# A change to a kernel

A Trainium2 kernel in raw Bass. Each change is traced through the code before it is run; then its result is given, and at the end why.

## The kernel

This version passes the check below. Parts that the changes do not touch are left out, as marked.

~~~python
import concourse.bass as bass
from concourse import mybir
from contextlib import ExitStack
F32 = mybir.dt.float32
F32R = mybir.dt.float32r
BF16 = mybir.dt.bfloat16
ALU = mybir.AluOpType
ACT = mybir.ActivationFunctionType
P = 128
EPS = 1e-5
ROPE_BASE = 10000.0
MASKED = -1.0e30
class Steps:
    def __init__(self, sem, per_round):
        self.sem, self.per_round, self.n = sem, per_round, 0
# ... lines 16 to 28 left out
class NormedChunks:
    def __init__(self, nc, ctx, tag, x, ident, N):
        _, self.TILES, self.C = x.shape
        self.x, self.ident, self.N = x, ident, N
        self.TPC = N // P
        self.KT = self.C // P
        TPC, C, KT = self.TPC, self.C, self.KT
        def sb(name, shape, dt):
            return ctx.enter_context(nc.sbuf_tensor(f"{tag}_{name}", shape, dt))
        def sem(name):
            return ctx.enter_context(nc.semaphore(f"{tag}_{name}"))
# ... lines 40 to 55 left out
        self.hi_ready = sem("xt_hi_ready")
        self.lo_ready = sem("xt_lo_ready")
# ... lines 58 to 79 left out
    def transpose(self, pe, c):
        pe.wait_ge(self.xn_ready, c + 1)
        for t in range(self.TPC):
            for k in range(self.KT):
                last = pe.transpose(self.xt_ps[:, k, t * P:(t + 1) * P], self.xn[:, t, k * P:(k + 1) * P],
                                    self.ident[:])
        last.then_inc(self.xt_done, 1)
# ... lines 87 to 96 left out
def ffn_phase(nc, tag, x, weights, ident, weights_ready, x_ready, out_rows):
    _, TILES, C = x.shape
    KT = C // P
    wg, wu, wd = weights
    BLKS = wd[0].shape[1]
    J = 4
    N = 512
    TPC = N // P
    CHUNKS = TILES // TPC
    assert BLKS == 2 and CHUNKS >= 3
    with ExitStack() as ctx:
        def sb(name, shape, dt):
            return ctx.enter_context(nc.sbuf_tensor(f"{tag}_{name}", shape, dt))
        def pb(name, shape, dt=F32):
            return ctx.enter_context(nc.psum_tensor(f"{tag}_{name}", shape, dt))
        def sem(name):
            return ctx.enter_context(nc.semaphore(f"{tag}_{name}"))
# ... lines 114 to 135 left out
        hi_ready = sem("hi_ready")
        lo_ready = sem("lo_ready")
        hs_free = sem("hs_free")
        y_done = sem("y_done")
        y_added = sem("y_added")
        stored = sem("stored")
        block = ctx.enter_context(nc.Block())
# ... lines 143 to 221 left out
        def _(dve):
            step = Steps(dve_step, per_round=BLKS * 10)
# ... lines 224 to 247 left out
            def add_down(c):
                dve.wait_ge(y_done, c + 1)
                rows = x[:, bass.ds(c * TPC, TPC), :].rearrange("p t c -> p (t c)")
# ... lines 251 to 277 left out
        def _(pool):
            def low_parts(c, blk):
                pool.wait_ge(hs_free, c * BLKS + blk + 1)
                for j in range(J):
                    pool.wait_ge(hi_ready, (c * BLKS + blk) * J + j + 1)
                    pool.tensor_tensor(hs_lo[:, blk, j, :], hs[:, j, :], hs_hi[:, blk, j, :].bitcast(F32),
                                       ALU.subtract).then_inc(lo_ready, 1)
            normed.exponents(pool)
            normed.inverse_deviation(pool, 0)
            with pool.Fori(0, CHUNKS - 1) as c:
                normed.inverse_deviation(pool, c + 1)
                low_parts(c, 0)
                low_parts(c, 1)
            low_parts(CHUNKS - 1, 0)
            low_parts(CHUNKS - 1, 1)
        @block.sync
        def _(sp):
            if out_rows is not None:
                with sp.Fori(0, CHUNKS) as c:
                    sp.wait_ge(y_added, c + 1)
                    sp.dma_start(out_rows[:, bass.ds(c * TPC, TPC), :],
                                 x[:, bass.ds(c * TPC, TPC), :]).then_inc(stored, 16)
                sp.wait_ge(stored, CHUNKS * 16)
            else:
                sp.wait_ge(y_added, CHUNKS)
def qkv_phase(nc, x, ident, wqkv, bias_cols, bv_row, cos_t, sin_t, q_rows, k_rows, v):
    w_hi, w_lo = wqkv
    N = 512
    B_T = x.shape[1] * P
    CHUNKS = B_T // N
    QM = 2
    UNITS = QM + 1
    _, KVH, _, HD = v.shape
    KV = KVH * HD
    with ExitStack() as ctx:
        def sb(name, shape, dt):
            return ctx.enter_context(nc.sbuf_tensor(f"qkv_{name}", shape, dt))
        def pb(name, shape, dt=F32):
            return ctx.enter_context(nc.psum_tensor(f"qkv_{name}", shape, dt))
        def sem(name):
            return ctx.enter_context(nc.semaphore(f"qkv_{name}"))
        normed = NormedChunks(nc, ctx, "qkv", x, ident, N)
        TPC, KT = normed.TPC, normed.KT
        biases = sb("biases", [P, 2 * UNITS], F32)
        bv = sb("bv", [P, KV], F32)
# ... lines 323 to 328 left out
        parts = sb("parts", [P, UNITS, 3, N], BF16)
# ... lines 330 to 335 left out
        turned_ready = sem("turned_ready")
        hi_ready = sem("hi_ready")
        rest_ready = sem("rest_ready")
        mid_ready = sem("mid_ready")
# ... lines 340 to 346 stand in the diff
            def units(c, first=False):
                normed.wait_split(pe, c)
                for u in range(UNITS):
                    if not (first and u < 2):
# ... lines 351 to 360 left out
            def values(c):
                pe.wait_ge(v_ready, c)
                col = 2 * UNITS * P
                for t in range(TPC):
                    rows = slice(t * P, (t + 1) * P)
# ... lines 366 to 378 left out
                values(c)
        @block.scalar
        def _(act):
            def part(c, u, i):
# ... lines 383 to 389 stand in the diff
                    act.activation(parts[:, u, 1, :], rest[:, u, :], ACT.Copy).then_inc(mid_ready, 1)
            with act.Fori(0, CHUNKS) as c:
                normed.high_parts(act, c)
                for u, i in ((0, 0), (1, 0), (0, 1), (2, 0), (1, 1), (2, 1)):
                    part(c, u, i)
        @block.vector
        def _(dve):
            def turn(c, u):
                n = c * UNITS + u
                dve.wait_ge(qk_done, n + 1)
                tokens = bass.ds(c * N, N)
                dve.scalar_tensor_tensor(out=by_cos[:, u, :], in0=qk_ps[u % 2][0][:], scalar=biases[:, 2 * u:2 * u + 1],
                                         in1=cos[:, tokens], op0=ALU.add, op1=ALU.mult)
                dve.scalar_tensor_tensor(out=by_sin[:, u, :], in0=qk_ps[u % 2][1][:],
                                         scalar=biases[:, 2 * u + 1:2 * u + 2], in1=sin[:, tokens],
                                         op0=ALU.add, op1=ALU.mult).then_inc(by_ready, 1)
            def lo_part(c, u):
                dve.wait_ge(mid_ready, c * UNITS + u + 1)
                dve.tensor_tensor(parts[:, u, 2, :], rest[:, u, :], parts[:, u, 1, :], ALU.subtract).then_inc(lo_ready, 1)
# ... lines 409 to 435 left out
        def _(pool):
            def add_turned(c, u):
                pool.wait_ge(by_ready, c * UNITS + u + 1)
                pool.tensor_tensor(turned[:, u, :], by_cos[:, u, :], by_sin[:, u, :], ALU.add).then_inc(turned_ready, 1)
            def leave_rest(c, u):
                pool.wait_ge(hi_ready, c * UNITS + u + 1)
                pool.tensor_tensor(rest[:, u, :], turned[:, u, :], parts[:, u, 0, :], ALU.subtract).then_inc(rest_ready, 1)
# ... lines 443 to 455 left out
            chunk(CHUNKS - 1, last=True)
        @block.sync
        def _(sp):
            sp.dma_start(biases[:], bias_cols).then_inc(tables_loaded, 16)
# ... lines 460 to 481 stand in the diff
    HEADS = q_rows.shape[0] // HD
    KVH = k_rows.shape[0] // HD
    B = q_rows.shape[2] // T
    GROUPS = B * KVH
    QPK = HEADS // KVH
    KB = T // P
# ... lines 488 to 496 stand in the diff
    CHUNK_FIRST = [[q for q, _, _ in S_UNITS].index(qc) for qc in range(QC)]
    CHUNK_LAST = [first - 1 for first in CHUNK_FIRST[1:]] + [SU - 1]
    M_UNITS = [(t, h, kc, min(N, (t + 1) * P - kc * N)) for t in range(KB) for kc in range(t // TPC + 1)
# ... lines 500 to 522 stand in the diff
        def pb(name, shape, dt=F32):
# ... lines 524 to 550 stand in the diff
        bo_loaded = sem("bo_loaded")
        v_staged = sem("v_staged")
        m_done = sem("m_done")
        m_taken = sem("m_taken")
        max_step = sem("max_step")
        shift_ready = sem("shift_ready")
        t_done = sem("t_done")
        shift_t_ready = sem("shift_t_ready")
        s_done = sem("s_done")
        exp_done = sem("exp_done")
# ... lines 561 to 566 stand in the diff
        def after(r, e):
            return (r, 1) if e == 0 else (r + 1, 0)
# ... lines 569 to 606 stand in the diff
                qc, kb, q0 = S_UNITS[u]
                n = g * SU + u
                if u == 0:
                    pe.wait_ge(v_staged, g + 1)
                if u in CHUNK_FIRST:
                    pe.wait_ge(o_taken, QC * g + qc)
                pe.wait_ge(exp_done, 2 * n + 2)
# ... lines 614 to 667 stand in the diff
                g = 2 * r + e
                step.n = (3 + 4) * e + 3 * qc
                dve.wait_ge(m_taken, g * MU + (MU if qc else MU_HALF))
                top = max_a[:, :, qc * TPC:(qc + 1) * TPC].rearrange("p h t -> p t h")
                if qc:
                    step.mark(dve.tensor_tensor(max_ab[:], top, max_b[:].rearrange("p h t -> p t h"), ALU.max))
                    dve.wait_ge(max_step, step.value(r))
                    top = max_ab[:]
                step.mark(dve.tensor_scalar(shift[qc][:, :, :, 0], top, -1.0, None, ALU.mult))
                dve.wait_ge(max_step, step.value(r))
                step.mark(dve.scalar_tensor_tensor(out=left[:], in0=top, scalar=-1.0, in1=shift[qc][:, :, :, 0],
                                                   op0=ALU.mult, op1=ALU.subtract))
                dve.wait_ge(max_step, step.value(r))
                step.mark(dve.tensor_copy(shift[qc][:, :, :, 1], left[:]))
                dve.wait_ge(max_step, step.value(r))
                dve.tensor_tensor(shift[qc][:, :, :, 2], left[:], shift[qc][:, :, :, 1], ALU.subtract)\
                   .then_inc(shift_ready, 1)
            def group(r, e):
                for m in range(MU):
                    m_unit(r, e, m)
# ... lines 688 to 693 stand in the diff
                group(r, 1)
        @block.scalar
        def _(act):
            def exponentials(r, e, u):
                g = 2 * r + e
                n = g * SU + u
                _, _, q0 = S_UNITS[u]
# ... lines 701 to 732 stand in the diff
            group(ROUNDS - 1, 0)
            group(ROUNDS - 1, 1, last=True)
        @block.gpsimd
        def _(pool):
            def mask(r, e, u):
# ... lines 738 to 744 stand in the diff
                g = 2 * r + e
                pool.tensor_copy(vs[e][:, :, 0:HD], v.rearrange("p h (b k) d -> p (h b k) d", b=B)
                                 [:, bass.ds(g * KB, KB), :]).then_inc(v_staged, 1)
            def add_bias(r, e):
                tile = x[:, bass.ds(2 * r + e, 1), :].rearrange("p a c -> p (a c)")
# ... lines 750 to 756 stand in the diff
                    if u == DIAGONAL[TPC - 1]:
                        add_bias(r, e)
            pool.memset(causal[:], 0.0).then_inc(masks_ready, 1)
            pool.wait_ge(masks_ready, 1)
            pool.affine_select(out=causal[:, N - P:], in_=causal[:, N - P:], compare_op=ALU.is_ge, fill=MASKED, base=0,
                               pattern=[[-1, P]], channel_multiplier=1).then_inc(masks_ready, 1)
            for e in range(2):
                pool.memset(sk[e][:], 1.0).then_inc(ones_ready, 1)
            for e in range(2):
                pool.memset(vs[e][:], 0.0).then_inc(ones_ready, 1)
            pool.wait_ge(ones_ready, 4)
            for e in range(2):
                pool.memset(vs[e][:, :, HD:HD + 1], 1.0).then_inc(ones_ready, 1)
# ... lines 770 to 772 left out
            with pool.Fori(0, ROUNDS - 1) as r:
                group(r, 0)
                group(r, 1)
            group(ROUNDS - 1, 0)
# ... lines 777 to 835 stand in the diff
        def pb(name, shape):
            return [ctx.enter_context(nc.psum_tensor(f"out_{name}{e}", shape, F32)) for e in range(2)]
        def sem(name):
            return ctx.enter_context(nc.semaphore(f"out_{name}"))
        sums = sb("sums", [P, KVH, P], F32)
        inverse = sb("inverse", [P, KVH * HPK, 1], F32)
        attn = sb("attn", [P, KVH * HPK, HD], F32)
        at_hi = sb("at_hi", [P, KT, P], F32R)
        at_lo = sb("at_lo", [P, KT, P], F32R)
# ... lines 845 to 851 stand in the diff
        at_done = sem("at_done")
        hi_ready = sem("hi_ready")
        lo_ready = sem("lo_ready")
        y_done = sem("y_done")
        y_added = sem("y_added")
        block = ctx.enter_context(nc.Block())
        ROUNDS = TILES // 2
# ... lines 859 to 902 stand in the diff
                        last = pe.matmul(y_ps[e][:], hs[:, k, :], ws[:, k, :], start=(i == 0), stop=(i == 3 * KT - 1))
                        i += 1
                last.then_inc(y_done, 1)
# ... lines 906 to 937 stand in the diff
        loaded = [ctx.enter_context(nc.semaphore(f"raw_loaded{n}")) for n in range(len(splits))]
        hi_done = ctx.enter_context(nc.semaphore("w_hi_done"))
        lo_done = ctx.enter_context(nc.semaphore("w_lo_done"))
        block = ctx.enter_context(nc.Block())
        pieces = [(n, read(raw), hi, lo) for n, (raw, (_, _, ps)) in enumerate(zip(raws, splits)) for read, hi, lo in ps]
        @block.sync
        def _(sp):
            sp.dma_start(x[:], x_rows).then_inc(x_loaded, 16)
            for raw, (rows, _, _), sem in zip(raws, splits, loaded):
                sp.dma_start(raw[:], rows).then_inc(sem, 16)
        @block.gpsimd
        def _(pool):
            make_identity(pool, ident, ident_ready)
            pool.wait_ge(ident_ready, 2)
            pool.tensor_copy(ident_bf[:], ident[:]).then_inc(ident_ready, 1)
        @block.scalar
        def _(act):
            for n, src, hi, _ in pieces:
                act.wait_ge(loaded[n], 16)
                act.activation(hi, src, ACT.Copy).then_inc(hi_done, 1)
        @block.vector
        def _(dve):
            for i, (n, src, hi, lo) in enumerate(pieces):
                dve.wait_ge(hi_done, i + 1)
                dve.tensor_tensor(lo, src, hi.bitcast(F32), ALU.subtract).then_inc(lo_done, 1)
# ... lines 963 to 969 stand in the diff
    KT, BLKS, J = C // P, HID // 512, 4
    KV = bv.shape[0]
    KVH = KV // HD
    with ExitStack() as ctx:
        def sb(name, shape, dt, on=ctx):
            return on.enter_context(nc.sbuf_tensor(name, shape, dt))
        def sem(name):
            return ctx.enter_context(nc.semaphore(name))
        x = sb("x", [P, TILES, C], F32)
        ident = sb("ident", [P, P], F32)
        ident_bf = sb("ident_bf", [P, P], BF16)
        parts = ("hi", "lo")
# ... lines 982 to 993 stand in the diff
                     w[0][:, k, b], w[1][:, k, b]) for b in range(BLKS) for k in range(KT)]
        def whole(w):
            return [(lambda raw: raw[:], w[0][:], w[1][:])]
        splits = [(w_gate.rearrange("(k p) n -> p k n", p=P), [P, KT, HID], by_blocks(wg)),
                  (w_up.rearrange("(k p) n -> p k n", p=P), [P, KT, HID], by_blocks(wu)),
                  (w_down.rearrange("(b p j) c -> p b j c", p=P, j=J), [P, BLKS, J, C], whole(wd)),
                  (w_qkv.rearrange("(k p) n -> p k n", p=P), [P, KT, w_qkv.shape[1]], whole(wqkv)),
# ... lines 1001 to 1012 stand in the diff
    inverse = (1.0 / np.float32(ROPE_BASE) ** (np.arange(0, HD, 2, dtype=np.float32) / np.float32(HD))).astype(np.float32)
    angles = np.outer(np.arange(T, dtype=np.float32), inverse).astype(np.float32)
    cos = np.repeat(np.cos(angles), 2, axis=1).T
# ... lines 1016 to 1020 left out
def kernel(**inputs):
# ... lines 1022 to 1026 left out
    B, T, C = x.shape
    HD = 8
    wq, wk, bq, bk = a["attn_Wq"], a["attn_Wk"], a["attn_bq"], a["attn_bk"]
    tiles = [wq[:, :P], wq[:, P:], np.concatenate([wk, wk], axis=1)]
    w_qkv = np.concatenate([w for t in tiles for w in (t, swapped(t))] + [a["attn_Wv"]], axis=1)
    b_tiles = [bq[:P], bq[P:], np.concatenate([bk, bk])]
    bias_cols = np.stack([b for t in b_tiles for b in (t, swapped(t))], axis=1)
    cos_t, sin_t = rope_tables(T, B, HD)
# ... lines 1035 to 1044 left out
~~~

## The check

Each version is built for the chip and then run in the instruction-level simulator with its race detector on. The run must end, and the outputs must be finite and agree with the reference within bounds. A version can fail by a data race, a semaphore race, a deadlock, NaN or inf, wrong values, a read of memory that it has not written, or a refusal by the build. The simulator fills memory that was never written with NaN and refuses most reads of bytes that still belong to an earlier tile.

## Change 1, to the kernel above

~~~diff
--- before.py
+++ after.py
@@ -340,7 +340,7 @@
         lo_ready = sem("lo_ready")
         v_ready = sem("v_ready")
         stored = [sem(f"stored{u}") for u in range(UNITS)]
-        Q_DMAS, K_DMAS = 3, 4
+        PARTS = 3
         block = ctx.enter_context(nc.Block())
         @block.tensor
         def _(pe):
@@ -383,7 +383,7 @@
                 n = c * UNITS + u
                 if i == 0:
                     act.wait_ge(turned_ready, n + 1)
-                    act.wait_ge(stored[u], 16 * (Q_DMAS if u < QM else K_DMAS) * c)
+                    act.wait_ge(stored[u], 16 * PARTS * c)
                     act.activation(parts[:, u, 0, :], turned[:, u, :], ACT.Copy).then_inc(hi_ready, 1)
                 else:
                     act.wait_ge(rest_ready, n + 1)
@@ -460,22 +460,20 @@
             sp.dma_start(bv[:], bv_row.partition_broadcast(P)).then_inc(tables_loaded, 16)
             sp.dma_start(cos[:], cos_t).then_inc(tables_loaded, 16)
             sp.dma_start(sin[:], sin_t).then_inc(tables_loaded, 16)
-            q_places = ((0, 1, 3),), ((3, 1, 2),), ((5, 1, 1),)
-            k_places = ((0, 3, 2), (5, 1, 1)), ((1, 3, 2),), ((2, 1, 1),)
             with sp.Fori(0, CHUNKS) as c:
                 tokens = bass.ds(c * N, N)
                 for u in range(UNITS):
-                    rows = q_rows[u * P:(u + 1) * P] if u < QM else k_rows
                     for part, ready in enumerate((hi_ready, mid_ready, lo_ready)):
+                        rows = (q_rows[u * P:(u + 1) * P, PARTS * part:PARTS * (part + 1), tokens] if u < QM
+                                else k_rows[:, part::PARTS, tokens])
+                        src = parts[:rows.shape[0], u, part, :]
                         sp.wait_ge(ready, c * UNITS + u + 1)
-                        for r0, step, times in (q_places if u < QM else k_places)[part]:
-                            src = parts[:rows.shape[0], u, part, :]
-                            sp.dma_start(rows[:, r0:r0 + step * (times - 1) + 1:step, tokens],
-                                         src[:, None, :].to_broadcast([rows.shape[0], times, N])).then_inc(stored[u], 16)
+                        sp.dma_start(rows, src[:, None, :].to_broadcast([rows.shape[0], PARTS, N]))\
+                          .then_inc(stored[u], 16)
             for u in range(UNITS):
-                sp.wait_ge(stored[u], 16 * (Q_DMAS if u < QM else K_DMAS) * CHUNKS)
+                sp.wait_ge(stored[u], 16 * PARTS * CHUNKS)
             sp.wait_ge(v_ready, CHUNKS)
-def attention_phase(nc, q_rows, k_rows, v, heads_out, ident_bf, x, bo_row, T, HD):
+def attention_phase(nc, q_rows, k_rows, v, sum_tiles, ident_bf, x, bo_row, T, HD):
     SPLIT = q_rows.shape[1]
     ROWS = SPLIT * HD
     SHIFT = 3
@@ -488,9 +486,8 @@
     N = 512
     QC = T // N
     TPC = N // P
-    HALF = P // 2
     SCALE = 1.0 / float(HD) ** 0.5
-    assert QPK == 4 and QC == 2 and GROUPS % 2 == 0 and ROWS + SHIFT <= HALF
+    assert QPK == 4 and QC == 2 and GROUPS % 2 == 0 and ROWS + SHIFT <= P
     S_UNITS = [(qc, kb, max(0, kb * P - qc * N)) for qc in range(QC) for kb in range(TPC * (qc + 1))]
     SU = len(S_UNITS)
     DIAGONAL = [u for u, (qc, kb, _) in enumerate(S_UNITS) if kb >= TPC * qc]
@@ -500,23 +497,31 @@
                for h in range(QPK)]
     MU = len(M_UNITS)
     MU_HALF = TPC * QPK
-    SLOTS = 4
-    M_AT = [[[] for _ in range(SLOTS)] for _ in range(SU)]
-    total = sum(N - q0 for _, _, q0 in S_UNITS)
+    AHEAD = 2
+    SHARES = (1 / 4, 1 / 4, 1 / 2)
+    width = [N - q0 for _, _, q0 in S_UNITS]
+    work = [width[u] + width[(u + AHEAD) % SU] for u in range(SU)]
     m_total = sum(n for *_, n in M_UNITS)
+    M_AT = [[[] for _ in SHARES] for _ in range(SU)]
     done = upto = 0
-    ahead = list(range(MU))
-    for u, (_, _, q0) in enumerate(S_UNITS):
-        for slot in range(SLOTS):
-            upto += (N - q0) / SLOTS
-            while ahead and done < m_total * upto / total:
-                m = ahead.pop(0)
+    left_over = list(range(MU))
+    order = [*range(SU - AHEAD, SU), *range(SU - AHEAD)]
+    for u in order:
+        for slot, share in enumerate(SHARES):
+            upto += work[u] * share
+            while left_over and done < m_total * upto / sum(work):
+                m = left_over.pop(0)
                 done += M_UNITS[m][3]
-                M_AT[u][slot].append(m)
-    M_AT[-1][-1] += ahead
-    SHIFT_SECOND = 0
-    SHIFT_FIRST = next(u for u in range(SU) if any(m >= MU_HALF for slot in M_AT[u] for m in slot)) + 1
-    assert SHIFT_SECOND < SHIFT_FIRST < SU - 1
+                M_AT[u][slot].append((1 + (u >= SU - AHEAD), m))
+    M_AT[SU - AHEAD - 1][-1] += [(1, m) for m in left_over]
+    SHIFT_AT = [next(u for u in order if any(m >= MU_HALF for slot in M_AT[u] for _, m in slot)) + 1, SU - AHEAD]
+    assert 0 < SHIFT_AT[0] < SU - AHEAD
+    M_BANKS = 3
+    M_FIRST = sum(len(slot) for u in order[:AHEAD] for slot in M_AT[u])
+    LENT = [M_FIRST + sum(len(slot) for units in M_AT[:SHIFT_AT[0]] for slot in units)
+            + sum(map(len, M_AT[SHIFT_AT[0]][:2])), sum(map(len, M_AT[SHIFT_AT[1]][:2]))]
+    LENT_START = [MU_HALF + QPK, M_FIRST - 1]
+    assert MU % M_BANKS == 0 and SU % (AHEAD + 1) == 0 and MU_HALF < LENT[0] < MU
     with ExitStack() as ctx:
         def sb(name, shape, dt):
             return ctx.enter_context(nc.sbuf_tensor(f"att_{name}", shape, dt))
@@ -524,27 +529,29 @@
             return ctx.enter_context(nc.psum_tensor(f"att_{name}", shape, dt))
         def sem(name):
             return ctx.enter_context(nc.semaphore(f"att_{name}"))
-        mq = [sb(f"mq{e}", [P, QPK // 2, T], BF16) for e in range(2)]
+        mq = [sb(f"mq{e}", [P, QPK, T], BF16) for e in range(2)]
         mk = [sb(f"mk{e}", [P, T], BF16) for e in range(2)]
-        sq = [sb(f"sq{e}", [P, QPK // 2, T], BF16) for e in range(2)]
+        sq = [sb(f"sq{e}", [P, QPK, T], BF16) for e in range(2)]
         sk = [sb(f"sk{e}", [P, T], BF16) for e in range(2)]
         vs = [sb(f"vs{e}", [P, KB, 32], F32) for e in range(2)]
-        probs = [sb(f"probs{e}", [P, QPK, N], F32) for e in range(2)]
+        probs = [sb(f"probs{i}", [P, QPK, N], F32) for i in range(AHEAD + 1)]
         causal = sb("causal", [P, N], F32)
-        scratch = [sb(f"scratch{i}", [P, N], BF16) for i in range(2)]
+        scratch = [sb(f"scratch{i}", [P, N], BF16) for i in range(M_BANKS)]
         max_a = sb("max_a", [P, QPK, KB], F32)
         max_b = sb("max_b", [P, QPK, TPC], F32)
         max_ab = sb("max_ab", [P, TPC, QPK], F32)
         left = sb("left", [P, TPC, QPK], F32)
         shift = [sb(f"shift{i}", [P, TPC, QPK, SHIFT], BF16) for i in range(QC)]
         shift_t = [sb(f"shift_t{i}", [QPK * SHIFT, N], BF16) for i in range(QC)]
+        sums = [sb(f"sums{qc}", [P, N], F32) for qc in range(QC)]
         bo = sb("bo", [P, x.shape[2]], F32)
         s_ps = [pb(f"s_ps{i}", [P, 2, N]) for i in range(2)]
-        m_ps = [pb(f"m_ps{i}", [P, N]) for i in range(2)]
+        m_ps = [pb(f"m_ps{i}", [P, N]) for i in range(M_BANKS)]
         o_ps = pb("o_ps", [P, N])
-        t_ps = pb("t_ps", [QPK * SHIFT, N], BF16)
+        t_ps = [ps[:QPK * SHIFT, :N // 2].bitcast(BF16) for ps in m_ps]
         masks_ready = sem("masks_ready")
         ones_ready = sem("ones_ready")
+        zeros_ready = sem("zeros_ready")
         m_loaded = [sem(f"m_loaded{e}") for e in range(2)]
         s_loaded = [sem(f"s_loaded{e}") for e in range(2)]
         shift_loaded = [sem(f"shift_loaded{i}") for i in range(QC)]
@@ -561,6 +568,7 @@
         masked = sem("masked")
         pv_done = sem("pv_done")
         o_taken = sem("o_taken")
+        sums_stored = [sem(f"sums_stored{qc}") for qc in range(QC)]
         passed = sem("passed")
         x_biased = sem("x_biased")
         block = ctx.enter_context(nc.Block())
@@ -569,38 +577,39 @@
         ROUNDS = GROUPS // 2
         @block.tensor
         def _(pe):
-            def m_unit(r, e, m):
+            def m_unit(r, e, m, lent=None):
                 g = 2 * r + e
                 t, h, kc, n = M_UNITS[m]
+                if lent is not None:
+                    pe.wait_ge(shift_t_ready, lent + 1)
                 if m == 0:
-                    pe.wait_ge(m_loaded[e], 16 * 4 * (r + 1))
-                if not (isinstance(g, int) and g * MU + m < 2):
-                    pe.wait_ge(m_taken, g * MU + m - 1)
-                rows = slice(HALF * (h % 2), HALF * (h % 2) + ROWS)
-                pe.matmul(m_ps[m % 2][:, :n], mq[e][rows, h // 2, t * P:(t + 1) * P],
-                          mk[e][rows, kc * N:kc * N + n], start=True, stop=True).then_inc(m_done, 1)
-            def transpose_shift(r, e, qc):
+                    pe.wait_ge(m_loaded[e], 16 * 2 * (r + 1))
+                if not (isinstance(g, int) and g * MU + m < M_BANKS):
+                    pe.wait_ge(m_taken, g * MU + m - M_BANKS + 1)
+                pe.matmul(m_ps[m % M_BANKS][:, :n], mq[e][:, h, t * P:(t + 1) * P], mk[e][:, kc * N:kc * N + n], start=True, stop=True).then_inc(m_done, 1)
+            def transpose_shift(r, e, qc, g1, m):
                 n = QC * (2 * r + e) + qc
                 pe.wait_ge(shift_ready, n + 1)
-                pe.wait_ge(shift_t_ready, n)
+                taken = g1 * MU + m - M_BANKS + 1
+                pe.wait_ge(m_taken, min(taken, GROUPS * MU) if isinstance(g1, int) else taken)
                 for t in range(TPC):
-                    last = pe.transpose(t_ps[:, t * P:(t + 1) * P],
+                    last = pe.transpose(t_ps[m % M_BANKS][:, t * P:(t + 1) * P],
                                         shift[qc][:, t, :, :].rearrange("p h s -> p (h s)"), ident_bf[:])
                 last.then_inc(t_done, 1)
+                return n
             def s_unit(r, e, u, pair):
                 g = 2 * r + e
                 n = g * SU + u
                 qc, kb, q0 = S_UNITS[u]
                 if pair == 0 and u == 0:
-                    pe.wait_ge(s_loaded[e], 16 * 4 * (r + 1))
+                    pe.wait_ge(s_loaded[e], 16 * 2 * (r + 1))
                 if pair == 0 and u in CHUNK_FIRST:
                     pe.wait_ge(shift_loaded[qc], 16 * QPK * (g + 1))
                 if not (isinstance(n, int) and n == 0):
                     pe.wait_ge(exp_done, 2 * n + pair - 1)
                 for half in range(2):
-                    rows = slice(HALF * half, HALF * half + ROWS + SHIFT)
-                    last = pe.matmul(s_ps[pair][:, half, q0:], sk[e][rows, kb * P:(kb + 1) * P],
-                                     sq[e][rows, pair, qc * N + q0:(qc + 1) * N], start=True, stop=True)
+                    last = pe.matmul(s_ps[pair][:, half, q0:], sk[e][:, kb * P:(kb + 1) * P],
+                                     sq[e][:, 2 * pair + half, qc * N + q0:(qc + 1) * N], start=True, stop=True)
                 last.then_inc(s_done, 1)
             def value_unit(r, e, u):
                 g = 2 * r + e
@@ -614,54 +623,58 @@
                 if u in DIAGONAL:
                     pe.wait_ge(masked, g * len(DIAGONAL) + DIAGONAL.index(u) + 1)
                 for h in range(QPK):
-                    last = pe.matmul(o_ps[32 * h:32 * (h + 1), q0:], vs[e][:, kb, :], probs[u % 2][:, h, q0:],
+                    last = pe.matmul(o_ps[32 * h:32 * (h + 1), q0:], vs[e][:, kb, :], probs[u % len(probs)][:, h, q0:],
                                      start=(u in CHUNK_FIRST), stop=(u in CHUNK_LAST))
                 last.then_inc(pv_done, 1)
-            def group(r, e, last=False):
+            def group(r, e, groups_left=GROUPS):
                 r1, e1 = after(r, e)
+                lent = None
                 for u in range(SU):
-                    def maxima(slot):
-                        if not last:
-                            for m in M_AT[u][slot]:
-                                m_unit(r1, e1, m)
-                    ru, eu, nu = (r, e, u + 1) if u < SU - 1 else (r1, e1, 0)
-                    ahead = u < SU - 1 or not last
-                    if ahead:
-                        s_unit(ru, eu, nu, 0)
-                    maxima(0)
-                    if ahead:
-                        s_unit(ru, eu, nu, 1)
-                    maxima(1)
-                    if u == SHIFT_SECOND:
-                        transpose_shift(r, e, 1)
-                    if u == SHIFT_FIRST and not last:
-                        transpose_shift(r1, e1, 0)
-                    maxima(2)
-                    value_unit(r, e, u)
-                    maxima(3)
-            pe.sem_inc(pv_done, 2)
+                    for slot in range(3):
+                        if slot < 2 and u + AHEAD < SU:
+                            s_unit(r, e, u + AHEAD, slot)
+                        elif slot < 2 and groups_left:
+                            s_unit(r1, e1, u + AHEAD - SU, slot)
+                        if slot == 2:
+                            if u == SHIFT_AT[0] and groups_left:
+                                lent = transpose_shift(r1, e1, 0, 2 * r1 + e1, LENT[0])
+                            if u == SHIFT_AT[1] and groups_left:
+                                lent = transpose_shift(r1, e1, 1, 2 * r1 + e1 + 1, LENT[1])
+                            value_unit(r, e, u)
+                        for ahead, m in M_AT[u][slot]:
+                            if ahead <= groups_left:
+                                m_unit(*((r1, e1) if ahead == 1 else (r + 1, e)), m, lent)
+                                lent = None
+            pe.sem_inc(pv_done, len(probs))
+            lent = None
             for m in range(MU):
-                m_unit(0, 0, m)
-                if m == MU_HALF + QPK:
-                    transpose_shift(0, 0, 0)
-            s_unit(0, 0, 0, 0)
-            s_unit(0, 0, 0, 1)
+                if m == LENT_START[0]:
+                    lent = transpose_shift(0, 0, 0, 0, m)
+                m_unit(0, 0, m, lent)
+                lent = None
+            for m in range(M_FIRST):
+                if m == M_FIRST - 1:
+                    lent = transpose_shift(0, 0, 1, 1, m)
+                m_unit(0, 1, m, lent)
+            for u in range(AHEAD):
+                s_unit(0, 0, u, 0)
+                s_unit(0, 0, u, 1)
             with pe.Fori(0, ROUNDS - 1) as r:
                 group(r, 0)
                 group(r, 1)
-            group(ROUNDS - 1, 0)
-            group(ROUNDS - 1, 1, last=True)
+            group(ROUNDS - 1, 0, groups_left=1)
+            group(ROUNDS - 1, 1, groups_left=0)
         @block.vector
         def _(dve):
             def m_unit(r, e, m):
                 t, h, kc, n = M_UNITS[m]
                 wait_apart(dve, m_done, (2 * r + e) * MU + m + 1, passed)
                 if kc == t // TPC:
-                    dve.tensor_tensor_reduce(out=scratch[m % 2][:, :n], in0=m_ps[m % 2][:, :n], in1=causal[:, N - n:],
+                    dve.tensor_tensor_reduce(out=scratch[m % M_BANKS][:, :n], in0=m_ps[m % M_BANKS][:, :n], in1=causal[:, N - n:],
                                              scale=1.0, scalar=-3.0e38, op0=ALU.add, op1=ALU.max,
                                              accum_out=max_a[:, h, t:t + 1]).then_inc(m_taken, 1)
                 else:
-                    dve.tensor_reduce(max_b[:, h, t - TPC:t - TPC + 1], m_ps[m % 2][:, :n], mybir.AxisListType.X,
+                    dve.tensor_reduce(max_b[:, h, t - TPC:t - TPC + 1], m_ps[m % M_BANKS][:, :n], mybir.AxisListType.X,
                                       ALU.max).then_inc(m_taken, 1)
             step = Steps(max_step, per_round=2 * (3 + 4))
             def split_maxima(r, e, qc):
@@ -688,6 +701,8 @@
                     if m == MU_HALF - 1:
                         split_maxima(r, e, 0)
                 split_maxima(r, e, 1)
+            for tile in (*mq, *mk, *sq):
+                dve.memset(tile[:], 0.0).then_inc(zeros_ready, 1)
             dve.wait_ge(masks_ready, 2)
             with dve.Fori(0, ROUNDS) as r:
                 group(r, 0)
@@ -701,32 +716,40 @@
                 act.wait_ge(pv_done, n + 1)
                 for pair in range(2):
                     act.wait_ge(s_done, 2 * n + pair + 1)
-                    act.activation(probs[u % 2][:, 2 * pair:2 * pair + 2, q0:], s_ps[pair][:, :, q0:], ACT.Exp,
+                    act.activation(probs[u % len(probs)][:, 2 * pair:2 * pair + 2, q0:], s_ps[pair][:, :, q0:], ACT.Exp,
                                    scale=SCALE).then_inc(exp_done, 1)
-            def take_shift(r, e, qc):
+            def take_shift(r, e, qc, m):
                 g = 2 * r + e
                 act.wait_ge(t_done, QC * g + qc + 1)
                 act.wait_ge(shift_loaded[qc], 16 * QPK * g)
-                act.activation(shift_t[qc][:], t_ps[:], ACT.Copy).then_inc(shift_t_ready, 1)
+                act.activation(shift_t[qc][:], t_ps[m % M_BANKS], ACT.Copy).then_inc(shift_t_ready, 1)
             def take_sums(r, e, qc):
                 g = 2 * r + e
-                act.wait_ge(pv_done, g * SU + CHUNK_LAST[qc] + 1 + 2)
-                act.activation(heads_out[:, bass.ds(g * T + qc * N, N)], o_ps[:], ACT.Copy).then_inc(o_taken, 1)
+                act.wait_ge(pv_done, g * SU + CHUNK_LAST[qc] + 1 + len(probs))
+                act.wait_ge(sums_stored[qc], 16 * g)
+                act.activation(sums[qc][:], o_ps[:], ACT.Copy).then_inc(o_taken, 1)
+            def store_sums(r, e, qc):
+                act.wait_ge(o_taken, QC * (2 * r + e) + qc + 1)
+                tile = e * KB + qc * TPC
+                act.dma_start(sum_tiles[tile:tile + TPC, :, bass.ds(r, 1), :].rearrange("t p a n -> p t (a n)"),
+                              sums[qc][:].rearrange("p (t n) -> p t n", n=P)).then_inc(sums_stored[qc], 16)
             def group(r, e, last=False):
                 r1, e1 = after(r, e)
                 for u in range(SU):
-                    if u < SU - 1:
-                        exponentials(r, e, u + 1)
+                    if u + AHEAD < SU:
+                        exponentials(r, e, u + AHEAD)
                     elif not last:
-                        exponentials(r1, e1, 0)
-                    if u == SHIFT_SECOND:
-                        take_shift(r, e, 1)
-                    if u == SHIFT_FIRST and not last:
-                        take_shift(r1, e1, 0)
+                        exponentials(r1, e1, u + AHEAD - SU)
+                    if u in SHIFT_AT and not last:
+                        qc = SHIFT_AT.index(u)
+                        take_shift(r1, e1, qc, LENT[qc])
                     if u in CHUNK_LAST:
                         take_sums(r, e, CHUNK_LAST.index(u))
-            take_shift(0, 0, 0)
-            exponentials(0, 0, 0)
+                        store_sums(r, e, CHUNK_LAST.index(u))
+            for qc in range(QC):
+                take_shift(0, 0, qc, LENT_START[qc])
+            for u in range(AHEAD):
+                exponentials(0, 0, u)
             with act.Fori(0, ROUNDS - 1) as r:
                 group(r, 0)
                 group(r, 1)
@@ -738,7 +761,7 @@
                 g = 2 * r + e
                 _, _, q0 = S_UNITS[u]
                 wait_apart(pool, exp_done, 2 * (g * SU + u) + 2, passed)
-                blk = probs[u % 2][:, :, q0:q0 + P]
+                blk = probs[u % len(probs)][:, :, q0:q0 + P]
                 pool.affine_select(out=blk, in_=blk, compare_op=ALU.is_ge, fill=0.0, base=0,
                                    pattern=[[0, QPK], [1, P]], channel_multiplier=-1).then_inc(masked, 1)
             def stage_values(r, e):
@@ -750,7 +773,7 @@
                 pool.tensor_tensor(tile, tile, bo[:], ALU.add).then_inc(x_biased, 1)
             def group(r, e, last=False):
                 if not last:
-                    pool.wait_ge(pv_done, (2 * r + e) * SU + 2)
+                    pool.wait_ge(pv_done, (2 * r + e) * SU + len(probs))
                     stage_values(*after(r, e))
                 for u in DIAGONAL:
                     mask(r, e, u)
@@ -777,59 +800,61 @@
             group(ROUNDS - 1, 1, last=True)
         @block.sync
         def _(sp):
-            q_groups = q_rows.rearrange("(g i j d) r t -> g j (d r) i t", i=QPK // 2, j=2, d=HD)
+            q_groups = q_rows.rearrange("(g i d) r t -> g (d r) i t", i=QPK, d=HD)
             k_groups = k_rows.rearrange("(g d) r t -> g (d r) t", d=HD)
+            LOADS = 2
             def load_m(r, e):
                 tokens = slice(e * T, (e + 1) * T)
-                for half in range(2):
-                    rows = slice(HALF * half, HALF * half + ROWS)
-                    sp.dma_start(mq[e][rows], q_groups[bass.ds(r, 1), half, :, :, tokens]
-                                 .rearrange("g r i t -> r (g i) t")).then_inc(m_loaded[e], 16)
-                    sp.dma_start(mk[e][rows], k_groups[bass.ds(r, 1), :, tokens]
-                                 .rearrange("g r t -> r (g t)")).then_inc(m_loaded[e], 16)
+                sp.dma_start(mq[e][:ROWS], q_groups[bass.ds(r, 1), :, :, tokens]
+                             .rearrange("g r i t -> r (g i) t")).then_inc(m_loaded[e], 16)
+                sp.dma_start(mk[e][:ROWS], k_groups[bass.ds(r, 1), :, tokens]
+                             .rearrange("g r t -> r (g t)")).then_inc(m_loaded[e], 16)
             def copy_s(r, e):
-                sp.wait_ge(m_loaded[e], 16 * 4 * (r + 1))
-                for half in range(2):
-                    rows = slice(HALF * half, HALF * half + ROWS)
-                    sp.dma_start(sq[e][rows], mq[e][rows]).then_inc(s_loaded[e], 16)
-                    sp.dma_start(sk[e][rows], mk[e][rows]).then_inc(s_loaded[e], 16)
+                sp.wait_ge(m_loaded[e], 16 * LOADS * (r + 1))
+                sp.dma_start(sq[e][:ROWS], mq[e][:ROWS]).then_inc(s_loaded[e], 16)
+                sp.dma_start(sk[e][:ROWS], mk[e][:ROWS]).then_inc(s_loaded[e], 16)
             def load_shift(r, e, qc):
                 sp.wait_ge(shift_t_ready, QC * (2 * r + e) + qc + 1)
                 for h in range(QPK):
-                    row = HALF * (h % 2) + ROWS
-                    sp.dma_start(sq[e][row:row + SHIFT, h // 2, qc * N:(qc + 1) * N],
+                    sp.dma_start(sq[e][ROWS:ROWS + SHIFT, h, qc * N:(qc + 1) * N],
                                  shift_t[qc][h * SHIFT:(h + 1) * SHIFT, :]).then_inc(shift_loaded[qc], 16)
+            def next_m(r, e):
+                sp.wait_ge(s_loaded[e], 16 * LOADS * (r + 1))
+                sp.wait_ge(m_done, MU * (2 * r + e + 1))
+                load_m(r + 1, e)
             def group(r, e, loads=True, last=False):
-                g = 2 * r + e
                 r1, e1 = after(r, e)
-                load_shift(r, e, 1)
                 if not last:
-                    sp.wait_ge(s_done, 2 * SU * g)
+                    sp.wait_ge(s_done, 2 * SU * (2 * r + e))
                     copy_s(r1, e1)
+                    load_shift(r1, e1, 0)
+                    load_shift(r1, e1, 1)
                 if loads:
-                    sp.wait_ge(s_loaded[e], 16 * 4 * (r + 1))
-                    sp.wait_ge(m_done, MU * (g + 1))
-                    load_m(r + 1, e)
-                if not last:
-                    load_shift(r1, e1, 0)
+                    next_m(r1, e1)
             sp.dma_start(bo[:], bo_row.partition_broadcast(P)).then_inc(bo_loaded, 16)
+            sp.wait_ge(zeros_ready, 6)
             load_m(0, 0)
             load_m(0, 1)
             sp.wait_ge(ones_ready, 2)
             copy_s(0, 0)
             load_shift(0, 0, 0)
-            with sp.Fori(0, ROUNDS - 1) as r:
+            load_shift(0, 0, 1)
+            next_m(0, 0)
+            with sp.Fori(0, ROUNDS - 2) as r:
                 group(r, 0)
                 group(r, 1)
+            group(ROUNDS - 2, 0)
+            group(ROUNDS - 2, 1, loads=False)
             group(ROUNDS - 1, 0, loads=False)
             group(ROUNDS - 1, 1, loads=False, last=True)
-            sp.wait_ge(o_taken, QC * GROUPS)
+            for qc in range(QC):
+                sp.wait_ge(sums_stored[qc], 16 * GROUPS)
             sp.wait_ge(x_biased, GROUPS)
-def output_phase(nc, heads_out, wo, ident, x, KVH, HD):
+def output_phase(nc, sum_tiles, wo, ident, x, HD):
     _, TILES, C = x.shape
     KT = C // P
+    KVH = sum_tiles.shape[2]
     HPK = C // HD // KVH
-    tiles = heads_out.rearrange("p (h n) -> p h n", h=KVH)
     with ExitStack() as ctx:
         def sb(name, shape, dt):
             return [ctx.enter_context(nc.sbuf_tensor(f"out_{name}{e}", shape, dt)) for e in range(2)]
@@ -845,7 +870,7 @@
         sums_ps = pb("sums_ps", [P, KVH, P])
         at_ps = pb("at_ps", [P, KT, P])
         y_ps = pb("y_ps", [P, C])
-        staged = sem("staged")
+        loaded = [sem(f"loaded{e}") for e in range(2)]
         sums_done = sem("sums_done")
         inverse_ready = sem("inverse_ready")
         attn_ready = sem("attn_ready")
@@ -859,44 +884,46 @@
         def skewed(engine, steps):
             S = len(steps) - 1
             FIRST = (S + 3) // 2
-            def tile(n, e, low=0, high=len(steps)):
+            def tile(r, n, low=0, high=len(steps)):
                 for k in range(low, high):
-                    steps[k](n - k, (e - k) % 2)
+                    steps[k](r + (n - k) // 2, (n - k) % 2)
             for n in range(2 * FIRST):
-                tile(n, n % 2, high=min(n, S) + 1)
+                tile(0, n, high=min(n, S) + 1)
             with engine.Fori(FIRST, ROUNDS) as r:
-                tile(2 * r, 0)
-                tile(2 * r + 1, 1)
-            for n in range(TILES, TILES + S):
-                tile(n, n % 2, low=n - TILES + 1)
-        def before(engine, signal, n):
-            if not (isinstance(n, int) and n < 2):
-                engine.wait_ge(signal, n - 1)
-        @block.gpsimd
-        def _(pool):
-            def stage(n, e):
-                before(pool, sums_done, n)
-                pool.tensor_copy(sums[e][:], tiles[:, :, bass.ds(n * P, P)]).then_inc(staged, 1)
-            skewed(pool, [stage])
+                tile(r, 0)
+                tile(r, 1)
+            for n in range(S):
+                tile(ROUNDS, n, low=n + 1)
+        def before(engine, signal, r, e):
+            if not (isinstance(r, int) and r < 1):
+                engine.wait_ge(signal, 2 * r + e - 1)
+        @block.sync
+        def _(sp):
+            def load(r, e):
+                before(sp, sums_done, r, e)
+                sp.dma_start(sums[e][:], sum_tiles[bass.ds(2 * r + e, 1)].rearrange("a p h n -> p (a h) n"))\
+                  .then_inc(loaded[e], 16)
+            skewed(sp, [load])
+            sp.wait_ge(y_added, TILES)
         @block.tensor
         def _(pe):
-            def transpose_sums(n, e):
-                pe.wait_ge(staged, n + 1)
-                before(pe, attn_ready, n)
+            def transpose_sums(r, e):
+                pe.wait_ge(loaded[e], 16 * (r + 1))
+                before(pe, attn_ready, r, e)
                 for h in range(KVH):
                     last = pe.transpose(sums_ps[e][:, h, :], sums[e][:, h, :], ident[:])
                 last.then_inc(sums_done, 1)
-            def transpose_attn(n, e):
-                pe.wait_ge(attn_ready, n + 1)
-                before(pe, lo_ready, n)
+            def transpose_attn(r, e):
+                pe.wait_ge(attn_ready, 2 * r + e + 1)
+                before(pe, lo_ready, r, e)
                 flat = attn[e][:].rearrange("p h d -> p (h d)")
                 for k in range(KT):
                     last = pe.transpose(at_ps[e][:, k, :], flat[:, k * P:(k + 1) * P], ident[:])
                 last.then_inc(at_done, 1)
-            def project(n, e):
-                pe.wait_ge(hi_ready, n + 1)
-                pe.wait_ge(lo_ready, n + 1)
-                before(pe, y_added, n)
+            def project(r, e):
+                pe.wait_ge(hi_ready, 2 * r + e + 1)
+                pe.wait_ge(lo_ready, 2 * r + e + 1)
+                before(pe, y_added, r, e)
                 i = 0
                 for k in range(KT):
                     for hs, ws in ((at_hi[e], wo[0]), (at_hi[e], wo[1]), (at_lo[e], wo[0])):
@@ -906,32 +933,29 @@
             skewed(pe, [transpose_sums, transpose_attn, project])
         @block.scalar
         def _(act):
-            def high_part(n, e):
-                act.wait_ge(at_done, n + 1)
-                before(act, y_done, n)
+            def high_part(r, e):
+                act.wait_ge(at_done, 2 * r + e + 1)
+                before(act, y_done, r, e)
                 act.activation(at_hi[e][:], at_ps[e][:], ACT.Copy).then_inc(hi_ready, 1)
             skewed(act, [high_part])
         @block.vector
         def _(dve):
-            def divide(n, e):
-                dve.wait_ge(sums_done, n + 1)
-                before(dve, at_done, n)
+            def divide(r, e):
+                dve.wait_ge(sums_done, 2 * r + e + 1)
+                before(dve, at_done, r, e)
                 rows = sums_ps[e][:].rearrange("p g (j d) -> p (g j) d", j=HPK)
                 dve.reciprocal(inverse[e][:], rows[:, :, HD:HD + 1]).then_inc(inverse_ready, 1)
-                dve.wait_ge(inverse_ready, n + 1)
+                dve.wait_ge(inverse_ready, 2 * r + e + 1)
                 dve.tensor_tensor(attn[e][:], rows[:, :, 0:HD], inverse[e][:].to_broadcast([P, KVH * HPK, HD]),
                                   ALU.mult).then_inc(attn_ready, 1)
-            def low_part(n, e):
-                dve.wait_ge(hi_ready, n + 1)
+            def low_part(r, e):
+                dve.wait_ge(hi_ready, 2 * r + e + 1)
                 dve.tensor_tensor(at_lo[e][:], at_ps[e][:], at_hi[e][:].bitcast(F32), ALU.subtract).then_inc(lo_ready, 1)
-            def add(n, e):
-                dve.wait_ge(y_done, n + 1)
-                tile = x[:, bass.ds(n, 1), :].rearrange("p a c -> p (a c)")
+            def add(r, e):
+                dve.wait_ge(y_done, 2 * r + e + 1)
+                tile = x[:, bass.ds(2 * r + e, 1), :].rearrange("p a c -> p (a c)")
                 dve.tensor_tensor(tile, y_ps[e][:], tile, ALU.add).then_inc(y_added, 1)
             skewed(dve, [divide, low_part, add])
-        @block.sync
-        def _(sp):
-            sp.wait_ge(y_added, TILES)
 def load_phase(nc, x, x_rows, ident, ident_bf, splits, x_loaded, ident_ready, weights_ready):
     with ExitStack() as ctx:
         raws = [ctx.enter_context(nc.sbuf_tensor(f"raw{n}", shape, F32)) for n, (_, shape, _) in enumerate(splits)]
@@ -963,7 +987,7 @@
             dve.wait_ge(lo_done, len(pieces))
             dve.wait_ge(ident_ready, 3)
             dve.sem_inc(weights_ready, 1)
-def build(nc, x_in, w_qkv, bias_cols, bv, w_o, bo, w_gate, w_up, w_down, cos_t, sin_t, out, HD=8, SPLIT=6):
+def build(nc, x_in, w_qkv, bias_cols, bv, w_o, bo, w_gate, w_up, w_down, cos_t, sin_t, out, HD=8, SPLIT=9):
     B, T, C = x_in.shape
     TILES = B * T // P
     HID = w_gate.shape[1]
@@ -982,12 +1006,15 @@
         wg = [sb(f"wg_{n}", [P, KT, BLKS, J, P], F32R) for n in parts]
         wu = [sb(f"wu_{n}", [P, KT, BLKS, J, P], F32R) for n in parts]
         wd = [sb(f"wd_{n}", [P, BLKS, J, C], F32R) for n in parts]
-        wqkv = [sb(f"wqkv_{n}", [P, KT, w_qkv.shape[1]], F32R) for n in parts]
         wo = [sb(f"wo_{n}", [P, KT, C], F32R) for n in parts]
+        v = sb("v", [P, KVH, TILES, HD], F32)
+        until_qkv = ctx.enter_context(ExitStack())
+        wqkv = [sb(f"wqkv_{n}", [P, KT, w_qkv.shape[1]], F32R, until_qkv) for n in parts]
         x_loaded, ident_ready, weights_ready = sem("x_loaded"), sem("ident_ready"), sem("weights_ready")
         x_rows = x_in.rearrange("b (t p) c -> p (b t) c", p=P)
         out_rows = out.rearrange("b (t p) c -> p (b t) c", p=P)
         q_rows = nc.dram_tensor("q_rows", [C, SPLIT, B * T], BF16).ap()
+        sum_tiles = nc.dram_tensor("sum_tiles", [TILES, P, KVH, P], F32).ap()
         k_rows = nc.dram_tensor("k_rows", [KV, SPLIT, B * T], BF16).ap()
         def by_blocks(w):
             return [(lambda raw, k=k, b=b: raw[:, k, b * 512:(b + 1) * 512].rearrange("q (p j) -> q j p", j=J),
@@ -1001,12 +1028,10 @@
                   (w_o.rearrange("(k p) n -> p k n", p=P), [P, KT, C], whole(wo))]
         load_phase(nc, x, x_rows, ident, ident_bf, splits, x_loaded, ident_ready, weights_ready)
         ffn_phase(nc, "ffn1", x, (wg, wu, wd), ident, weights_ready, x_loaded, None)
-        with ExitStack() as attention:
-            v = sb("v", [P, KVH, TILES, HD], F32, attention)
-            qkv_phase(nc, x, ident, wqkv, bias_cols, bv, cos_t, sin_t, q_rows, k_rows, v)
-            heads_out = sb("heads_out", [P, KVH * B * T], F32, attention)
-            attention_phase(nc, q_rows, k_rows, v, heads_out, ident_bf, x, bo, T, HD)
-            output_phase(nc, heads_out, wo, ident, x, KVH, HD)
+        qkv_phase(nc, x, ident, wqkv, bias_cols, bv, cos_t, sin_t, q_rows, k_rows, v)
+        until_qkv.close()
+        attention_phase(nc, q_rows, k_rows, v, sum_tiles, ident_bf, x, bo, T, HD)
+        output_phase(nc, sum_tiles, wo, ident, x, HD)
         ffn_phase(nc, "ffn2", x, (wg, wu, wd), ident, weights_ready, x_loaded, out_rows)
 def rope_tables(T, B, HD):
     import numpy as np
~~~

### Trace

1. Hunks in order.
- qkv: `PARTS = 3` replaces the DMA counts; `stored[u]` waits become `16 * PARTS * c`; stores use `q_rows[..., 3*part:3*part+3]` and `k_rows[:, part::3]`; SPLIT goes 6 to 9.
- attention constants: AHEAD, M_AT, SHIFT_AT, LENT, LENT_START.
- buffers: mq/sq become [P,4,T], probs 3, scratch 3, m_ps 3; t_ps becomes a view of m_ps; new `sums`, `zeros_ready`, `sums_stored`.
- PE, DVE, Act, Pool and SP loops of attention.
- output phase: loads from DRAM `sum_tiles`; `skewed` is re-indexed by (r, e).
- build: `v` allocated early, `wqkv` closed after qkv, new DRAM tensor.

2. Shapes. Two 128-column q tiles give C=256; HD=8 gives 32 heads; QPK=4 gives KVH=8. QC=2 gives T=1024, KB=8, TPC=4. The `2*r+e` indexing with `e * T` tokens means B=2, so GROUPS=16, ROUNDS=8, TILES=16. ROWS=9*8=72, and 72+3<=128.

3. qkv. Each (c,u) now issues three DMAs, so after c rounds `stored[u]` is 48c, matching Act's wait and the final 48*CHUNKS. q rows are 000111222 and k rows 012012012: all nine products once. For u=2, `rows.shape[0]` is 64 and the source is `parts[:64, 2, part, :]` broadcast to [64,3,512]; the destination has the same shape. Counts and values agree.

4. M_AT by hand. Widths are 512,384,256,128,512,512,512,512,512,384,256,128; work is 768,512,768,640,1024,1024,1024,896,768,512,768,512 and sums to 9216; m_total is 18432, ratio 2. Order starts at u=10: slots take m0-2, m3-4, m5-7. u=11: m8, m9, m10. So M_FIRST=11. u=0: m11, m12, m13. u=1: m14, none, m15. u=2: m16, m17, m18. u=3: m19, m20, m21-24. The first u with m>=16 is 2, so SHIFT_AT=[3,10]. LENT[0]=11+8+2=21 and LENT[1]=5. LENT_START=[20,10]. MU=48 is divisible by 3, SU=12 is divisible by 3, and 16<21<48: the asserts hold.

5. Can the lent bank be overwritten or read too early? At u=3 slot 2, PE transposes into bank 21%3=0 after `m_taken` reaches g1*48+19, which includes m18. The next m unit is exactly m21, with `lent`, waiting `shift_t_ready >= n+1`. At u=10 the bank is 5%3=2, and m5 of the group two ahead is next in slot 2. Prologue: m20 uses bank 2, then m10 of group 1 uses bank 1; Act's `take_shift(0,0,qc,LENT_START[qc])` names the same banks. In group 14, `min(taken, 768)` waits for all maxima. No unordered access remains.

6. Is the view legal? `[:12, :256].bitcast(BF16)` is 12x512 bf16, 1 KiB of one bank. Each transpose writes 128 elements, even and starting on a word, which the Trainium skill's PSUM page allows; the next m matmul has start=True. Act reads only what four transposes wrote. PSUM uses 4+3+1=8 banks.

7. Is `shift[qc]` rewritten under a transpose? DVE rewrites qc0 for g+1 after m15 of g+1; PE issued the old transpose before m21 of g. Matmuls complete in program order per the TensorE page, so `m_done` covers it. qc1: transposed before m5 of g+1, rewritten after m47 of g+1. Closed.

8. probs and s_ps. Exponentials of unit n wait `pv_done >= n+1`; with the initial 3 that means n-2 units finished, including n-3, the last user of probs[n%3]. 12%3=0 keeps this across groups. `s_unit` waits 2n+pair-1, the exponential of n-1 for the same pair. For n=1 the waits are 1 and 2, which Act reaches from `exponentials(0,0,0)` after both take_shifts, whose transposes PE issued earlier.

9. Could Act and PE block each other at u=3? Act does exp of u5 (needs u0..u2 valued), then take_shift. PE has issued s of u5, transposes, values u3, then waits at m21. Act copies, m21 proceeds, then take_sums frees u4 through `o_taken`. At u=10: exp of g+1 unit 0 needs values through u9; the s units precede the transpose. At the end, Act's `last=True` and PE's `groups_left=0` both skip shifts; group 14 performs both of group 15.

10. SP, group g: waits `s_done >= 24g`, copies into sq[e1], loads both shifts for g+1, then loads mq for g+3. The qc1 shift appears at u10 of g and is needed at u2 of g+1. Mq for g+2 was requested after all m of g finished, at u9 of g-1, and is needed at u10 of g. Prologue `next_m(0,0)` loads (1,0); six loop rounds reach (7,0); `group(6,0)` loads (7,1). Overwrites of mq wait both `s_loaded` and `m_done`. Shift_t reuse waits `shift_loaded[qc]` >= 64*g. No cycle appears.

11. Full-height operands: who writes rows 72..127? DVE's six memsets zero mq, mk, sq; `sp.wait_ge(zeros_ready, 6)` precedes every load, and PE follows the loads. sk is 1.0 from Pool, covered by `ones_ready >= 2`. Rows 72-74 of sq get the shift; 75+ are 0 times 1. Finite, and the values are right.

12. q_groups: (d r) merges at stride 2048 into 72 rows, i is the head; h keeps its head number. `scratch[m%3]` reuse follows m-3 through m_taken and m_done. Pool waits 12g+3 before restaging, so group g-1 is finished with vs.

13. sums: Act waits `sums_stored[qc] >= 16*g` before rewriting and its own `o_taken` before the DMA. Tile is e*8+qc*4, shape [128,4,128] both sides. SP's final waits of 256 on both semaphores put all DRAM writes before output loads. All o_ps rows are written since each head fills 32.

14. skewed: with S=2, FIRST=2; tile(r,0) calls (r,0),(r-1,1),(r-1,0); tile(r,1) calls (r,1),(r,0),(r-1,1). Tail: (7,1),(7,0), then (7,1). The load has S=0: r=0, then 1..7. `before` for r=1 waits 1 or 2, correct. `loaded[e] >= 16*(r+1)` has one DMA outstanding per semaphore.

15. Space: attention adds about 27 KiB but the 64 KiB heads_out is gone. wqkv is the last persistent allocation before the phases, so closing it is LIFO. `wait_apart` is in left-out lines.

16. No fault is found. The riskiest new access is the transpose into a lent maxima bank; it is closed by `pe.wait_ge(m_taken, ...)` before it and `pe.wait_ge(shift_t_ready, lent + 1)` at the very next unit of that bank. Residual risk lies in the size-changing bitcast and in unseen lines. The forecast is a pass.

Verdict before the run: it passes the check (chance of passing: 84 in 100).

### Result

The version passed the check.

## Why change 1 passed

A near version deadlocked:

~~~text
DeadlockException: Deadlock detected!
simulate(): machine quiescent with 13 timeline(s) still parked — deadlock:
  The program has branches, so an instruction said to be still to come may never run.
  Core 0: PE is stuck at I-3182 (Matmult, kernel.py:595): att_m_taken (Sem165) is 768 and must be >= 771. Everything found on this core that adds to it has run; DVE I-6664 (ISA, kernel.py:672) is the last in program order.
  Core 0: PL is stuck at I-4714 (EventSemaphore, just before kernel.py:764): att_exp_done (Sem171) is 362 and must be >= 364. ACT I-4405 (Activation, kernel.py:718) would add 1, but comes 3 instructions after I-4401, where ACT is stuck; 21 more instructions would add to it.
[cut]
~~~

From that version to this one:

~~~diff
--- before.py
+++ after.py
@@ -591,5 +591,6 @@
                 n = QC * (2 * r + e) + qc
                 pe.wait_ge(shift_ready, n + 1)
-                pe.wait_ge(m_taken, g1 * MU + m - M_BANKS + 1)
+                taken = g1 * MU + m - M_BANKS + 1
+                pe.wait_ge(m_taken, min(taken, GROUPS * MU) if isinstance(g1, int) else taken)
                 for t in range(TPC):
                     last = pe.transpose(t_ps[m % M_BANKS][:, t * P:(t + 1) * P],
~~~

The break-prone place is the second shift transpose in the last pair of groups. PE's `group(ROUNDS - 1, 0, groups_left=1)` at `u == SHIFT_AT[1]` (10) calls `transpose_shift(r1, e1, 1, 2 * r1 + e1 + 1, LENT[1])`, so `g1` is 16 while GROUPS is 16, and `LENT[1]` is 5. The unclamped wait asks for 16*48 + 5 - 3 + 1 = 771. Only 16*48 = 768 maxima exist.

The near version stopped exactly there: `att_m_taken` "is 768 and must be >= 771". This version waits for `min(taken, GROUPS * MU)`, 768, which DVE reaches. All maxima have then been read, so every m_ps bank is free. In the loop `g1` peaks at 15, where the full threshold is reachable.

Pool's line follows: 364 is the mask of group 15, unit 1 (n = 181). Its exponential needs `pv_done` 182, that is 179 finished value units, the last being group 14 u=10, which PE issues after the blocked transpose. By the code, Act stops before that exponential: at u=10 of group 14 it enters `take_shift` for group 15, whose `t_done` wait needs the blocked transpose. The message places Act's stop three instructions ahead of the exponential but does not print its wait, so this part is read from the code.

The rule comes from the code and the message: a wait may not exceed the total of increments that exist.

The trace in hindsight. The forecast was right. Step 5 decided it: it names `min(taken, 768)` in group 14, and step 4's hand count gives the `LENT[1]` of 5 that the 771 confirms. It did not say that m5 of a group 16 never exists. Step 15 is false: "attention adds about 27 KiB"; mq and sq add 16, probs 8, scratch 1 and sums 4, which is 29 KiB, still below the 64 KiB released. Steps 2 and 15 leaned on inferred shapes and left-out lines; the message's 768 agrees with 16 groups of 48. The pass settles the doubts over the size-changing bitcast and the space for the simulator and build; the chip was not run.

To carry over. When a loop body that looks ahead is reused for the last groups, compute each wait's threshold there and compare it with the total number of increments the program ever makes.
